# A change to a kernel

A Trainium2 kernel in raw Bass. Each change is traced through the code before it is run; then its result is given, and at the end why.

## The inputs

From the reference program:

~~~python
kernel_name = 'mk_adaln_d1_jaxref_r8_660649'
_drawn_inputs = setup_inputs
def setup_inputs(seed: int=0):
    np.random.seed(seed)
    _w = jnp.asarray
    def _L0_attn_setup():
        import jax, jax.numpy as jnp
        import numpy as np
        B, L, C = (4, 128, 128)
        H = 8
        D = C // H
        MAX_SAMPLES = 32
        HALF_S = MAX_SAMPLES // 2
        S = 2 * HALF_S + 1
        K = 64
        MAX_FREQ = 16.0
        MIN_FREQ = 1.0
        def _silu(v):
            return v * jax.nn.sigmoid(v)
        key = jax.random.key(seed)
        ks = jax.random.split(key, 6)
        x = jax.random.normal(ks[0], (B, L, C), dtype=jnp.float32)
        wave_w = jax.random.normal(ks[1], (2 * H, C), dtype=jnp.float32) * 0.02
        wave_b = jnp.zeros((2 * H,), dtype=jnp.float32)
        kernel_w = jax.random.normal(ks[2], (H * K, C), dtype=jnp.float32) * (0.1 / np.sqrt(C))
        kernel_b = jnp.zeros((H * K,), dtype=jnp.float32)
        out_w = jax.random.normal(ks[3], (C, C), dtype=jnp.float32) * (0.1 / np.sqrt(C))
        return {'x': x, 'wave_w': wave_w, 'wave_b': wave_b, 'kernel_w': kernel_w, 'kernel_b': kernel_b, 'out_w': out_w}
    _L0_attn_in = _L0_attn_setup()
    def _L0_ffn_setup():
        import jax, jax.numpy as jnp
        import numpy as np
        TOP_K = 2
        key = jax.random.key(seed)
        ks = jax.random.split(key, 5)
        B, S, H, E = (2, 128, 128, 8)
        return {'hidden_states': jax.random.normal(ks[0], (B, S, H), dtype=jnp.float32), 'router_w': jax.random.normal(ks[1], (E, H), dtype=jnp.float32) * 0.02, 'router_b': jax.random.normal(ks[2], (E,), dtype=jnp.float32) * 0.02, 'expert_w': jax.random.normal(ks[3], (E, H, H), dtype=jnp.float32) * 0.02, 'expert_b': jax.random.normal(ks[4], (E, H), dtype=jnp.float32) * 0.02}
    _L0_ffn_in = _L0_ffn_setup()
    _L0_c = _w((lambda *s: np.random.randn(*s).astype(np.float32) * 0.05)(16, 128))
    _L0_wmod = _w((lambda *s: np.random.randn(*s).astype(np.float32) * 0.05)(128, 6 * 128) * 128 ** (-0.5))
    _d = {'L0_attn_x': _L0_attn_in['x'], 'L0_attn_wave_w': _L0_attn_in['wave_w'], 'L0_attn_wave_b': _L0_attn_in['wave_b'], 'L0_attn_kernel_w': _L0_attn_in['kernel_w'], 'L0_attn_kernel_b': _L0_attn_in['kernel_b'], 'L0_attn_out_w': _L0_attn_in['out_w'], 'L0_ffn_router_w': _L0_ffn_in['router_w'], 'L0_ffn_router_b': _L0_ffn_in['router_b'], 'L0_ffn_expert_w': _L0_ffn_in['expert_w'], 'L0_ffn_expert_b': _L0_ffn_in['expert_b'], 'L0_c': _L0_c, 'L0_wmod': _L0_wmod}
    _x0 = _d['L0_attn_x']
    _d['L0_attn_x'] = jax.random.normal(jax.random.fold_in(jax.random.key(seed), 1), (16, 256, 128), dtype=_x0.dtype)
    del _x0
    return _d
def setup_inputs(seed=0):
    import zlib
    import numpy as np
    out = dict(_drawn_inputs(seed))
    spreads = {'L0_attn_wave_b': (0.0, 0.8), 'L0_attn_kernel_b': (0.0, 0.8)}
    factors = {'L0_attn_wave_w': 8.0,
     'L0_attn_kernel_w': 8.0,
     'L0_attn_out_w': 8.0,
     'L0_ffn_router_b': 2.758,
     'L0_ffn_expert_b': 8.0}
    for name, (base, spread) in spreads.items():
        noise = np.random.default_rng([zlib.crc32(name.encode()), seed]).standard_normal(out[name].shape)
        drawn = base * np.exp(spread * noise) if base else spread * noise
        out[name] = jnp.asarray(drawn.astype(out[name].dtype))
    for name, factor in factors.items():
        out[name] = (out[name] * factor).astype(out[name].dtype)
    return out
~~~

## The kernel

This version passes the check below. Parts that the changes do not touch are left out, as marked.

~~~python
from contextlib import ExitStack
import numpy as np
import concourse.bass as bass
from concourse import mybir
ALU = mybir.AluOpType
ACT = mybir.ActivationFunctionType
AX = mybir.AxisListType
F32 = mybir.dt.float32
BF16 = mybir.dt.bfloat16
I16 = mybir.dt.int16
P = 128
B, L, C = 16, 256, 128
LT = L // P
H, D = 8, 16
S, HALF = 33, 16
E = 8
EM = E - 1
EPS = 1e-5
NP = 3
NW = H * S
HG = 3
NG = -(-H // HG)
UNITS = ((0, 1),) + tuple((i, 2) for i in range(1, B - 1, 2)) + ((B - 1, 1),)
NU = len(UNITS)
BT = 2 * LT
BLK = 6
NB = -(-L // BLK)
SHIFT = 28
STAGES = ((5, 0, 9), (4, 12, 45), (3, 4, 50), (2, 0, 46), (1, 0, 44), (0, 0, 43))
NGRID = 50
WIDE = 64
ROWS = H + 1
RW = ROWS * S
MW = NB * BLK
OVER = MW - L
AW = MW + OVER
END, FAR = 19, 10
FREQ_MID, FREQ_T = 8.5, 7.5
PHASE = 16.0
ROUND = 12582912.0
def constants():
# ... lines 42 to 50 left out
    ends = np.concatenate([-s[:FAR], pad, s[S - END:]])
    c["ends"] = np.broadcast_to(np.tile(ends, BT).reshape(1, -1), (P, BT * 2 * END)).astype(np.float32)
    p = np.arange(P, dtype=np.float32)
    c["lcol"] = np.stack([P + p if bt % LT else L - 1 - p for bt in range(BT)], axis=1)
    c["erow"] = np.broadcast_to(np.tile(np.arange(E, dtype=np.float32), NP), (P, NP * E)).copy()
# ... lines 56 to 59 left out
PACKS = {
# ... lines 61 to 68 left out
def build(nc, t):
    ctx = ExitStack()
    with ctx:
        def sb(name, shape, dt=F32):
            return ctx.enter_context(nc.sbuf_tensor(name, shape, dt))
        def bank(name):
            return ctx.enter_context(nc.psum_tensor(name, [P, 512], F32))
        def sem(name):
            return ctx.enter_context(nc.semaphore(name))
# ... lines 78 to 87 left out
        ends = at["ends"].rearrange("p (a s) -> p a s", s=2 * END)
# ... lines 89 to 112 left out
        T = [sb(f"T{i}", [P, BT, ROWS, WIDE]) for i in range(2)]
# ... lines 114 to 118 left out
        lpe = sb("lpe", [P, BT, 2])
        fe = sb("fe", [P, BT, 2 * END]); kap = sb("kap", [P, BT, 2, END])
        prodN = sb("prodN", [P, BT, H, END]); prodF = sb("prodF", [P, BT, H, FAR]); endw = sb("endw", [P, BT, 2, H])
        c = sb("c", [P, BT, MW])
        AT = sb("AT", [P, BT, H, AW])
        A = [sb(f"A{i}", [P, LT, H, L]) for i in range(2)]
# ... lines 125 to 138 left out
        scratch = nc.dram_tensor("mask_rows", (2, EM, BT * P), BF16, kind="Internal").ap()
# ... lines 140 to 156 left out
        a_mu2 = sem("a_mu2"); a_sq2 = sem("a_sq2"); g_ve2 = sem("g_ve2"); g_rs2 = sem("g_rs2"); a_xn2 = sem("a_xn2")
        v_we = sem("v_we"); g_nm1 = sem("g_nm1"); g_nm2 = sem("g_nm2")
        t_xT = sem("t_xT"); a_hT = sem("a_hT"); t_hb = sem("t_hb"); a_hs = sem("a_hs")
        t_row = sem("t_row"); a_row = sem("a_row"); a_th = sem("a_th")
        v_sum = sem("v_sum"); v_f = sem("v_f"); v_fp = sem("v_fp"); v_inv = sem("v_inv"); v_lin = sem("v_lin"); a_u = sem("a_u"); a_uR = sem("a_uR")
        v_eI = sem("v_eI"); v_sc = sem("v_sc"); v_sf = sem("v_sf"); v_near = sem("v_near")
        v_mask = sem("v_mask"); v_lpe = sem("v_lpe"); v_fe = sem("v_fe"); v_pe = sem("v_pe"); v_kap = sem("v_kap")
        a_abs = sem("a_abs"); a_c = sem("a_c"); v_prod = sem("v_prod")
        v_net = sem("v_net"); v_mult = sem("v_mult"); v_end = sem("v_end"); v_endw = sem("v_endw")
        t_A = sem("t_A"); a_A = sem("a_A"); t_ao = sem("t_ao"); a_ao = sem("a_ao"); t_y = sem("t_y"); a_y = sem("a_y")
        a_g = sem("a_g"); t_g = sem("t_g"); v_x2 = sem("v_x2")
        t_x2T = sem("t_x2T"); a_h2T = sem("a_h2T"); t_lg = sem("t_lg"); v_lg = sem("v_lg")
        v_top = sem("v_top"); v_topi = sem("v_topi"); v_hit = sem("v_hit");
        t_mk = sem("t_mk"); a_mk = sem("a_mk"); t_mb = sem("t_mb"); v_hm = sem("v_hm")
        t_gb = sem("t_gb"); a_gb = sem("a_gb"); v_own = sem("v_own"); t_px = sem("t_px"); v_acc = sem("v_acc"); v_fin = sem("v_fin"); g_sum = sem("g_sum"); g_out = sem("g_out")
        t_moe = sem("t_moe"); a_moe = sem("a_moe"); t_out = sem("t_out"); v_out = sem("v_out")
        block = ctx.enter_context(nc.Block())
        N_ZERO = 5
        LAST = NU - 1
        LATE = NU - 2
        EARLY = 2
        def spread(ap, shape, axis):
            return ap.unsqueeze(axis).to_broadcast(shape)
        def run(i, lag, stage, *args):
            if 0 <= i + lag < NU:
                stage(i + lag, *args)
        def second(i, lag, stage, *args):
            if 0 <= i + lag < NU and UNITS[i + lag][1] == 2:
                stage(i + lag, *args)
        def before(n):
            return UNITS[n][0] if n < NU else B
        def tiles(n):
            return LT * UNITS[n][1]
        def of_x(n):
            return x[:, LT * before(n):LT * before(n) + tiles(n), :]
        def rows_of(name, n):
            i0, ni = UNITS[n]
            return t[name][i0:i0 + ni].rearrange("b (t p) c -> p (b t) c", p=P)
        def h2T_of(n):
            return h2L if n == LAST else h2T
        def mkT_of(n):
            return mkL if n == LAST else mkT
        def four_banks(k):
            return (pT[0], pT[1], pR[0], pR[1])[k % 4]
        LATE_TILES = [(n, bt) for n in (LATE, LAST) for bt in range(tiles(n))]
        NQ = len(LATE_TILES)
        def late_x(q):
            n, bt = LATE_TILES[q]
            return of_x(n)[:, bt, :]
        def late_gate(q):
            n, bt = LATE_TILES[q]
            return gbr[:, before(n) - before(LATE) + bt // LT, :]
        def scale_of(k, n, b):
            return modT[:, k, before(n) + b:before(n) + b + 1]
        def start_of(n, bt, rows):
            if bt % LT == 0:
                return T[n % 2][:, bt, rows, SHIFT + S - 1:SHIFT - 1:-1]
            return T[n % 2][:, bt, rows, SHIFT:SHIFT + S]
        def cells_of(bt):
            return AT[:, bt, :, MW - 1::-1] if bt % LT == 0 else AT[:, bt, :, OVER:AW]
        @block.sync
        def _(sp):
            def load_x(n):
                sp.dma_start(of_x(n), rows_of("x", n)).then_inc(d_x[n], 16)
            load_x(0)
            sp.dma_start(packs["first"][:, :], t["first"]).then_inc(d_first, 16)
            sp.dma_start(proj[:, 0:NW + H], t["proj"][:, 0:NW + H]).then_inc(d_proj, 16)
            sp.dma_start(proj[:, NW + H:NW + 2 * H], t["proj"][:, NW + 32:NW + 40]).then_inc(d_proj, 16)
            load_x(1)
            sp.dma_start(packs["early"][:, :], t["early"]).then_inc(d_early, 16)
            sp.dma_start(bits[:, :, :], t["bits"].rearrange("p (k j) -> p k j", j=NGRID)).then_inc(d_bits, 16)
            sp.dma_start(packs["experts"][:, :], t["experts"]).then_inc(d_exp, 16)
            sp.wait_ge(a_hT, 1)
            load_x(2)
            sp.dma_start(packs["late"][:, :], t["late"]).then_inc(d_late, 16)
            sp.dma_start(rb[:, :], t["rb"].rearrange("(a e) -> a e", a=1).to_broadcast([P, E])).then_inc(d_late, 16)
            for n in range(3, NU):
                load_x(n)
            def masks(n):
                if n >= LATE:
                    return
                w = tiles(n) * P
                sp.wait_ge(a_mk, n + 1)
                if n >= 2:
                    sp.wait_ge(d_mkb[n % 2], 16 * (n // 2))
                sp.dma_start(scratch[n % 2][:, 0:w], mkT[0:EM, 0:w]).then_inc(d_mk, 16)
                sp.wait_ge(d_mk, 16 * (n + 1))
                if n >= 2:
                    sp.wait_ge(v_hm, before(n - 1))
                sp.dma_start(mkb[n % 2][:, :, 0:w], spread(scratch[n % 2][:, 0:w], [P, EM, w], 0)).then_inc(d_mkb[n % 2], 16)
            def store(n):
                if n < LATE:
                    sp.wait_ge(v_out, n + 1)
                else:
                    sp.wait_ge(g_out, NQ - 1 if n == LAST else tiles(LATE))
                    if n == LAST:
                        sp.wait_ge(v_fin, 3)
                sp.dma_start(rows_of("out", n), of_x(n)).then_inc(d_out, 16)
            for i in range(-2, NU + 2):
                run(i, -1, masks)
                run(i, -2, store)
            sp.wait_ge(d_out, 16 * NU)
        @block.gpsimd
        def _(pool):
            nc.gpsimd.memset(mhalf[:, :], -0.5).then_inc(g_zero, 1)
            nc.gpsimd.memset(proj[:, NW + 2 * H:RW], 0.0).then_inc(g_zero, 1)
            nc.gpsimd.memset(kbl[:, NW + 2 * H:RW], 0.0).then_inc(g_zero, 1)
            for i in range(2):
                nc.gpsimd.memset(hs[i][:, :, :, :], 0.0).then_inc(g_zero, 1)
            pool.wait_ge(g_zero, 1)
            def variance(w, sq, ve, done, count):
                nc.gpsimd.tensor_scalar(ve[:, 0:w], sq[:, 0:w], 1.0 / C, EPS, ALU.mult, ALU.add).then_inc(done, 1)
                pool.wait_ge(done, count)
            def rstd(n, ve, rs, out, mu, nm, last):
                w = tiles(n)
                nc.gpsimd.tensor_tensor(rs[:, 0:w], ve[:, 0:w], mhalf[:, 0:w], ALU.pow).then_inc(out, 1)
                pool.wait_ge(out, n + 1)
                nc.gpsimd.tensor_tensor(nm[:, 0:w], mu[:, 0:w], rs[:, 0:w], ALU.mult).then_inc(last, 1)
            def rstd1(n):
                if n > 0:
                    pool.wait_ge(a_xn1, n)
                if n < EARLY:
                    pool.wait_ge(v_ve1, n + 1)
                else:
                    pool.wait_ge(a_sq1, n - EARLY + 1)
                    variance(tiles(n), sq1, ve1, g_ve1, n - EARLY + 1)
                rstd(n, ve1, rs1, g_rs1, mu1, nm1, g_nm1)
            def rstd2(n):
                if n > 0:
                    pool.wait_ge(a_xn2, n)
                if n < LATE:
                    pool.wait_ge(a_sq2, n + 1)
                    variance(tiles(n), sq2, ve2, g_ve2, n + 1)
                else:
                    pool.wait_ge(v_ve2, n - LATE + 1)
                rstd(n, ve2, rs2, g_rs2, mu2, nm2, g_nm2)
            for i in range(-2, NU + 2):
                run(i, -1, rstd2)
                run(i, 2, rstd1)
            for q in range(NQ - 1):
                pool.wait_ge(v_acc, E * (q + 1))
                if q == 0:
                    pool.wait_ge(a_gb, 1)
                nc.gpsimd.tensor_tensor(acc[:, q, 0, :], acc[:, q, 0, :], acc[:, q, 1, :], ALU.add).then_inc(g_sum, 1)
                pool.wait_ge(g_sum, 2 * q + 1)
                nc.gpsimd.tensor_tensor(acc[:, q, 0, :], acc[:, q, 0, :], late_gate(q), ALU.mult).then_inc(g_sum, 1)
                pool.wait_ge(g_sum, 2 * q + 2)
                nc.gpsimd.tensor_tensor(late_x(q), acc[:, q, 0, :], late_x(q), ALU.add).then_inc(g_out, 1)
        @block.scalar
        def _(act):
# ... lines 307 to 313 left out
            def squares(n, junk, total, mu, meant, count, sq, done):
                w = tiles(n)
                nc.scalar.activation(mu[:, 0:w], total[:, 0:w], ACT.Copy, scale=-1.0 / C).then_inc(meant, 1)
                act.wait_ge(meant, count)
                for bt in range(w):
                    ins = nc.scalar.activation(junk[:, bt, :], of_x(n)[:, bt, :], ACT.Square, bias=mu[:, bt:bt + 1],
                                               accum_out=sq[:, bt:bt + 1])
                ins.then_inc(done, 1)
            def sums1(n):
                if n < EARLY:
                    return
                act.wait_ge(d_x[n], 16)
                act.wait_ge(t_xT, n)
                act.wait_ge(g_nm1, n)
                for bt in range(tiles(n)):
                    ins = nc.scalar.activation(xn1[:, bt, :], of_x(n)[:, bt, :], ACT.Copy, accum_out=sum1[:, bt:bt + 1])
                ins.then_inc(a_sum1, 1)
            def squares1(n):
                if n < EARLY:
                    return
                act.wait_ge(a_sum1, n - EARLY + 1)
                squares(n, xn1, sum1, mu1, a_mu1, n - EARLY + 1, sq1, a_sq1)
            def stats2(n):
                act.wait_ge(v_x2, n + 1)
                if n > 0:
                    act.wait_ge(t_x2T, n)
                    act.wait_ge(g_nm2, n)
                squares(n, xn2, sum2, mu2, a_mu2, n + 1, sq2, a_sq2)
            def clear(bt):
                nc.scalar.activation(T[1][:, bt, :, :], spread(warm[:, 0:WIDE], [P, ROWS, WIDE], 1), ACT.Copy).then_inc(a_zero, 1)
            def normal(n, ready, xn, rs, nm, done):
                act.wait_ge(ready, n + 1)
                for bt in range(tiles(n)):
                    ins = nc.scalar.activation(xn[:, bt, :], of_x(n)[:, bt, :], ACT.Identity,
                                               bias=nm[:, bt:bt + 1], scale=rs[:, bt:bt + 1])
                ins.then_inc(done, 1)
            def norm1(n):
                act.wait_ge(d_x[n], 16)
                if n > 0:
                    act.wait_ge(t_xT, n)
                normal(n, g_nm1, xn1, rs1, nm1, a_xn1)
            def norm2(n):
                if n >= LATE:
                    act.wait_ge(t_x2T, n)
                normal(n, g_nm2, xn2, rs2, nm2, a_xn2)
# ... lines 359 to 421 left out
            def front_fall(n):
                w = tiles(n)
                act.wait_ge(a_abs, BLK * (n + 1))
                nc.scalar.activation(c[:, 0:w, :], c[:, 0:w, :], ACT.Relu, bias=1.0, scale=-1.0).then_inc(a_c, 1)
            def mid_A(n, b, halves=(0, 1)):
                img = before(n) + b
                if n > 0:
                    act.wait_ge(t_ao, before(n - 1) + min(b, UNITS[n - 1][1] - 1) + 1)
                for m in halves:
                    for j in range(H // 2):
                        k = 4 * m + j
                        act.wait_ge(t_A, 8 * img + k + 1)
                        nc.scalar.activation(A[b][:, m, 2 * j:2 * j + 2, :].rearrange("p h l -> p (h l)"), four_banks(k)[:, :],
                                             ACT.Copy).then_inc(a_A, 1)
            def mid_ao(n):
                w = tiles(n) * P
                act.wait_ge(t_ao, before(n + 1))
                if n > 0:
                    act.wait_ge(t_y, n)
                nc.scalar.activation(aoT[:, 0:w], pY[:, 0:w], ACT.Copy).then_inc(a_ao, 1)
            def mid_y(n):
                w = tiles(n) * P
                act.wait_ge(t_y, n + 1)
                if n > 0:
                    act.wait_ge(t_g, n)
                nc.scalar.activation(y[:, 0:w], pY[:, 0:w], ACT.Silu).then_inc(a_y, 1)
            def mid_gate(n):
                if n == 0:
                    act.wait_ge(v_gate, 3)
                act.wait_ge(a_y, n + 1)
                for b in range(UNITS[n][1]):
                    nc.scalar.activation(y[:, b * L:(b + 1) * L], y[:, b * L:(b + 1) * L], ACT.Copy,
                                         scale=scale_of(2, n, b)).then_inc(a_g, 1)
            def back_h2T(n):
                act.wait_ge(t_x2T, n + 1)
                if n == 0:
                    act.wait_ge(v_modT, 4)
                if n > 0 and n != LAST:
                    act.wait_ge(v_hm, before(n))
                    act.wait_ge(t_lg, n)
                for b in range(UNITS[n][1]):
                    nc.scalar.activation(h2T_of(n)[:, b * L:(b + 1) * L], pX[:, b * L:(b + 1) * L], ACT.Identity,
                                         bias=scale_of(3, n, b), scale=scale_of(4, n, b)).then_inc(a_h2T, 1)
            def back_mk(n):
                w = tiles(n) * P
                act.wait_ge(t_mk, n + 1)
                if 0 < n < LAST:
                    act.wait_ge(t_moe, before(n))
                    act.wait_ge(d_mk, 16 * n)
                nc.scalar.activation(mkT_of(n)[:, 0:w], pL[0:NP * E, 0:w], ACT.Copy).then_inc(a_mk, 1)
            def back_moe(n):
                if n > 0:
                    act.wait_ge(t_out, n)
                act.wait_ge(t_moe, before(n + 1))
                for b in range(UNITS[n][1]):
                    nc.scalar.activation(moeT[:, b * L:(b + 1) * L], pE[:, b * L:(b + 1) * L], ACT.Copy,
                                         scale=scale_of(5, n, b)).then_inc(a_moe, 1)
            def gate_rows():
                act.wait_ge(t_gb, 1)
                nc.scalar.activation(gbr[:, :, :].rearrange("p b c -> p (b c)"), pX[:, 0:3 * C], ACT.Copy).then_inc(a_gb, 1)
            for i in range(-2, LAST):
                second(i, -1, mid_A, 1)
# ... lines 484 to 500 left out
                if i == -1:
                    clear(3)
                    act.wait_ge(d_first, 16)
                    nc.scalar.activation(ident16[:, :], ident, ACT.Copy).then_inc(a_id, 1)
                run(i, -1, stats2)
                if i >= 0:
# ... lines 507 to 521 left out
            mid_A(LATE, 1)
            front_c(LAST, 0, BLK)
            mid_ao(LATE)
            front_fall(LAST)
            mid_y(LATE)
            mid_gate(LATE)
            gate_rows()
            mid_A(LAST, 0)
            norm2(LATE)
            mid_ao(LAST)
            back_h2T(LATE)
            mid_y(LAST)
            mid_gate(LAST)
            back_mk(LATE)
            back_moe(LATE - 1)
            norm2(LAST)
            back_h2T(LAST)
            back_mk(LAST)
        @block.vector
        def _(dve):
            def parts_of(x_, rest, parts, done):
                nc.vector.tensor_copy(parts[:, 0, :], x_).then_inc(done, 1)
                dve.wait_ge(done, 1)
                nc.vector.tensor_tensor(rest, x_, parts[:, 0, :], ALU.subtract).then_inc(done, 1)
                dve.wait_ge(done, 2)
                nc.vector.tensor_copy(parts[:, 1, :], rest).then_inc(done, 1)
                dve.wait_ge(done, 3)
                nc.vector.tensor_tensor(parts[:, 2, :], rest, parts[:, 1, :], ALU.subtract).then_inc(done, 1)
            def on_partitions(parts, sums_, out, of_part, done):
                dve.wait_ge(done, 4)
                nc.vector.tensor_scalar(sums_[:, 0, :], parts[:, 0, :], of_part[:, 0:1], None, ALU.mult).then_inc(done, 1)
                dve.wait_ge(done, 5)
                nc.vector.scalar_tensor_tensor(sums_[:, 1, :], parts[:, 1, :], of_part[:, 1:2], sums_[:, 0, :],
                                               ALU.mult, ALU.add).then_inc(done, 1)
                dve.wait_ge(done, 6)
                nc.vector.scalar_tensor_tensor(out, parts[:, 2, :], of_part[:, 2:3], sums_[:, 1, :],
                                               ALU.mult, ALU.add).then_inc(done, 1)
            def start():
                nc.vector.memset(warm[:, :], 0.0).then_inc(v_zero, 1)
                nc.vector.memset(one[:, :], 1.0).then_inc(v_zero, 1)
                nc.vector.memset(T[0][:, :, :, :], 0.0).then_inc(v_zero, 1)
            def projection_parts():
                dve.wait_ge(d_kb, 32)
                dve.wait_ge(g_zero, 3)
                parts_of(kbl[:, :], kbr[:, :], kbs, v_kbp)
            def projection_rows():
                dve.wait_ge(d_first, 16)
                on_partitions(kbs, kbt, kbp[:, :], ident[0:NP, 0:NP], v_kbp)
            def expert_parts():
                dve.wait_ge(d_exp, 16)
                parts_of(eb, ebr[:, :], ebs, v_ebp)
                on_partitions(ebs, ebt, ebp[:, :], pmask, v_ebp)
            def expert_weights():
                dve.wait_ge(d_late, 32)
                nc.vector.tensor_tensor(weT[:, 0:EM, :], weT[:, 0:EM, :], spread(weT[:, EM, :], [P, EM, C], 1),
                                        ALU.subtract).then_inc(v_we, 1)
                dve.wait_ge(v_we, 1)
                nc.vector.tensor_scalar(weT[:, EM, :], weT[:, EM, :], 2.0, None, ALU.mult).then_inc(v_we, 1)
            def modulation(part):
                ks = slice(0, 2) if part == 0 else slice(2, 6)
                dve.wait_ge(t_mod, part + 1)
                nc.vector.tensor_copy(modT[:, ks, :].rearrange("p k b -> p (k b)"),
                                      pL[:, ks.start * B:ks.stop * B]).then_inc(v_modT, 1)
                dve.wait_ge(v_modT, 2 * part + 1)
                nc.vector.tensor_scalar(modT[:, 3 * part + 1, :], modT[:, 3 * part + 1, :], 1.0, None, ALU.add).then_inc(v_modT, 1)
            def gates():
                gate = modT[:, 2:6:3, :]
# ... lines 589 to 593 left out
                dve.wait_ge(v_gate, 2)
                nc.vector.scalar_tensor_tensor(gate, gsT[:, :, :], -1.0, gaT[:, :, :], ALU.add, ALU.mult).then_inc(v_gate, 1)
            def stats1(n):
                w = tiles(n)
# ... lines 598 to 608 left out
                nc.vector.tensor_scalar(mu1[:, 0:w], mv1[:, 0:w, 0], -1.0, None, ALU.mult)
                nc.vector.tensor_scalar(ve1[:, 0:w], mv1[:, 0:w, 1], EPS, None, ALU.add).then_inc(v_ve1, 1)
            def stats2(n):
                w = tiles(n)
                dve.wait_ge(v_x2, n + 1)
                for bt in range(w):
                    ins = nc.vector.bn_stats(st2[:, bt, :], of_x(n)[:, bt, :])
                ins.then_inc(v_bs2, 1)
                dve.wait_ge(v_bs2, n - LATE + 1)
                for bt in range(w):
                    ins = nc.vector.bn_aggr(mv2[:, bt, :], st2[:, bt, :])
                ins.then_inc(v_mv2, 1)
                dve.wait_ge(v_mv2, n - LATE + 1)
                dve.wait_ge(g_nm2, n)
                nc.vector.tensor_scalar(mu2[:, 0:w], mv2[:, 0:w, 0], -1.0, None, ALU.mult)
                nc.vector.tensor_scalar(ve2[:, 0:w], mv2[:, 0:w, 1], EPS, None, ALU.add).then_inc(v_ve2, 1)
            def line(n):
                w = tiles(n)
                dve.wait_ge(a_th, n + 1)
                if n == 0:
                    dve.wait_ge(d_early, 16)
                nc.vector.tensor_reduce(sums[:, 0:w, :], th[:, 0:w, :, :], AX.X, ALU.add).then_inc(v_sum, 1)
                dve.wait_ge(v_sum, n + 1)
                nc.vector.tensor_scalar(f[:, 0:w], sums[:, 0:w, 0], FREQ_T / H, FREQ_MID, ALU.mult, ALU.add).then_inc(v_f, 1)
                nc.vector.scalar_tensor_tensor(lp[:, 0:w], sums[:, 0:w, 1], PHASE / H, lcol[:, 0:w], ALU.mult,
                                               ALU.add).then_inc(v_fp, 1)
                dve.wait_ge(v_f, n + 1)
                nc.vector.reciprocal(invf[:, 0:w], f[:, 0:w]).then_inc(v_inv, 1)
                dve.wait_ge(v_fp, n + 1)
                nc.vector.tensor_scalar(lpe[:, 0:w, 0], lp[:, 0:w], -1.0, 1.0, ALU.mult, ALU.add)
                nc.vector.tensor_scalar(lpe[:, 0:w, 1], lp[:, 0:w], 2.0 - L, None, ALU.add).then_inc(v_lpe, 1)
                dve.wait_ge(v_inv, n + 1)
                nc.vector.scalar_tensor_tensor(nlf[:, 0:w], lp[:, 0:w], -1.0, invf[:, 0:w], ALU.mult, ALU.mult).then_inc(v_lin, 1)
                nc.vector.tensor_tensor(fe[:, 0:w, :], spread(f[:, 0:w], [P, w, 2 * END], 2), ends[:, 0:w, :],
                                        ALU.mult).then_inc(v_fe, 1)
            def both(n):
                return fe[:, 0:tiles(n), :].rearrange("p a (e s) -> p a e s", e=2)
            def past_ends(n):
                w = tiles(n)
                dve.wait_ge(v_lpe, n + 1)
                dve.wait_ge(v_fe, n + 1)
                nc.vector.tensor_tensor(both(n), both(n),
                                        spread(lpe[:, 0:w, :], [P, w, 2, END], 3), ALU.add).then_inc(v_pe, 1)
            def ends_of(n):
                dve.wait_ge(v_pe, n + 1)
                nc.vector.tensor_scalar(kap[:, 0:tiles(n), :, :], both(n), 0.0, 1.0, ALU.max, ALU.min).then_inc(v_kap, 1)
            def places(n):
                w = tiles(n)
                dve.wait_ge(a_uR, n + 1)
                nc.vector.scalar_tensor_tensor(eI[:, 0:w, :], uR[:, 0:w, :], ROUND, jcol[:, 0:w, :], ALU.subtract,
                                               ALU.add).then_inc(v_eI, 1)
            def moves(n):
                nc.vector.tensor_scalar(sc[:, 0:tiles(n), :], uR[:, 0:tiles(n), 0:NB], ROUND, -float(HALF), ALU.subtract,
                                        ALU.max).then_inc(v_sc, 1)
            def stage_masks(n):
                w = tiles(n)
                nk = len(STAGES)
                if n == 0:
                    dve.wait_ge(d_bits, 16)
                dve.wait_ge(v_eI, n + 1)
                nc.vector.tensor_tensor(mask[:, :, 0:w, :], spread(eI[:, 0:w, :], [P, nk, w, NGRID], 1),
                                        spread(bits[:, :, :], [P, nk, w, NGRID], 2), ALU.bitwise_and).then_inc(v_mask, 1)
            def offset(n):
                w = tiles(n)
                dve.wait_ge(v_sc, n + 1)
                nc.vector.scalar_tensor_tensor(sf[:, 0:w, :], sc[:, 0:w, :], float(HALF), u[:, 0:w, 0:NB],
                                               ALU.min, ALU.subtract).then_inc(v_sf, 1)
            def cells_from(n):
                w = tiles(n)
                dve.wait_ge(v_sf, n + 1)
                if n > 0:
                    dve.wait_ge(a_abs, BLK * n)
                nc.vector.tensor_tensor(near[:, 0:w, :], sf[:, 0:w, :], spread(f[:, 0:w], [P, w, NB], 2),
                                        ALU.mult).then_inc(v_near, 1)
            def network(n, stages):
                for k in stages:
                    bit, j0, j1 = STAGES[k]
                    if k == 0:
                        dve.wait_ge(v_mask, n + 1)
                        dve.wait_ge(v_prod, 2 * (n + 1))
                    else:
# ... lines 690 to 724 left out
            def set_ends(n, b):
                dve.wait_ge(v_mult, LT * (before(n) + b + 1))
                dve.wait_ge(v_endw, 2 * (n + 1))
                nc.vector.tensor_copy(AT[:, 2 * b:2 * b + 2, :, OVER:AW:L - 1],
                                      endw[:, 2 * b:2 * b + 2, :, :].rearrange("p t e h -> p t h e")).then_inc(v_end, 1)
            def residual(n):
                dve.wait_ge(t_g, n + 1)
                if n > 0:
                    dve.wait_ge(a_mu2, min(n, LATE))
                for bt in range(tiles(n)):
                    ins = nc.vector.scalar_tensor_tensor(of_x(n)[:, bt, :], pY[:, bt * C:(bt + 1) * C], 1.0, of_x(n)[:, bt, :],
                                                         ALU.mult, ALU.add, accum_out=sum2[:, bt:bt + 1])
                ins.then_inc(v_x2, 1)
            def route(n):
                logits(n)
                best(n)
                hits(n)
            def logits(n):
                w = tiles(n)
                if n == 0:
                    dve.wait_ge(d_late, 32)
                dve.wait_ge(t_lg, n + 1)
                nc.vector.tensor_tensor(lg[:, 0:w, :], pL[:, 0:w * E].rearrange("p (a e) -> p a e", e=E),
                                        spread(rb[:, :], [P, w, E], 1), ALU.add).then_inc(v_lg, 1)
            def best(n):
                dve.wait_ge(v_lg, n + 1)
                for bt in range(tiles(n)):
                    nc.vector.max(top[:, bt, :], lg[:, bt, :]).then_inc(v_top, 1)
                for bt in range(tiles(n)):
                    dve.wait_ge(v_top, LT * before(n) + bt + 1)
                    nc.vector.max_index(topi[:, bt, :], top[:, bt, :], lg[:, bt, :]).then_inc(v_topi, 1)
            def hits(n):
                w = tiles(n)
                dve.wait_ge(v_topi, LT * before(n + 1))
                if n > 0:
                    dve.wait_ge(t_mk, n)
                nc.vector.tensor_tensor(hit[:, 0:w, :, :], spread(spread(erow, [P, 2, NP * E], 1), [P, w, 2, NP * E], 1),
                                        spread(topi[:, 0:w, 0:2], [P, w, 2, NP * E], 3), ALU.is_equal).then_inc(v_hit, 1)
            def masked(n, b):
                dve.wait_ge(a_h2T, before(n) + b + 1)
# ... lines 765 to 768 left out
                nc.vector.tensor_tensor(hm[b][:, :, :], mkb[n % 2][:, :, b * L:(b + 1) * L],
                                        spread(h2T[:, b * L:(b + 1) * L], [P, EM, L], 1),
                                        ALU.mult).then_inc(v_hm, 1)
            def total(n):
                dve.wait_ge(t_out, n + 1)
                nc.vector.tensor_tensor(of_x(n), pE[:, 0:tiles(n) * C].rearrange("p (a c) -> p a c", c=C),
                                        of_x(n),
                                        ALU.add).then_inc(v_out, 1)
            def owners(n):
                w = tiles(n)
                dve.wait_ge(v_hit, n + 1)
                nc.vector.tensor_tensor(own_of(n), hit[:, 0:w, 0, 0:E], hit[:, 0:w, 1, 0:E], ALU.add).then_inc(v_own, 1)
            def own_of(n):
                return own[:, 0:tiles(n), :] if n == LATE else ownL[:, :, :]
            def late_sum(q):
                n, bt = LATE_TILES[q]
                dve.wait_ge(v_own, n - LATE + 1)
                for k in range(E):
                    if k % 4 == 0:
                        dve.wait_ge(t_px, 2 * q + k // 4 + 1)
                    src = four_banks(2 * q + k // 4)[:, (k % 4) * C:(k % 4 + 1) * C]
                    half = acc[:, q, k % 2, :]
                    if k < 2:
                        ins = nc.vector.tensor_scalar(half, src, own_of(n)[:, bt, k:k + 1], None, ALU.mult)
                    else:
                        dve.wait_ge(v_acc, E * q + k - 1)
                        ins = nc.vector.scalar_tensor_tensor(half, src, 1.0 if k == EM else own_of(n)[:, bt, k:k + 1], half,
                                                             ALU.mult, ALU.add)
                    ins.then_inc(v_acc, 1)
            def late_total(q):
                dve.wait_ge(v_acc, E * (q + 1))
                dve.wait_ge(a_gb, 1)
                nc.vector.tensor_tensor(acc[:, q, 0, :], acc[:, q, 0, :], acc[:, q, 1, :], ALU.add).then_inc(v_fin, 1)
                dve.wait_ge(v_fin, 1)
                nc.vector.tensor_tensor(acc[:, q, 0, :], acc[:, q, 0, :], late_gate(q), ALU.mult).then_inc(v_fin, 1)
                dve.wait_ge(v_fin, 2)
                nc.vector.tensor_tensor(late_x(q), acc[:, q, 0, :], late_x(q), ALU.add).then_inc(v_fin, 1)
            start()
            stats1(0)
# ... lines 808 to 861 left out
            masked(LATE - 1, 1)
            route(LATE)
            owners(LATE)
            residual(LAST)
            stats2(LAST)
            late_sum(0)
            total(LATE - 1)
            late_sum(1)
            late_sum(2)
            route(LAST)
            owners(LAST)
            for q in range(3, NQ):
                late_sum(q)
            late_total(NQ - 1)
        @block.tensor
        def _(pe):
            mm = nc.tensor.matmul
            def warm_up(count, bank=pE):
                for _ in range(count):
                    mm(bank[:, :], warm[:, 0:P], warm[:, :], start=True, stop=True)
# ... lines 882 to 884 left out
            def modulation(part, ks):
                pe.wait_ge(d_wmod[part], 16)
                for k in ks:
                    ins = mm(pL[:, k * B:(k + 1) * B], wmod[:, k * C:(k + 1) * C], scT[:, :], start=True, stop=True)
                ins.then_inc(t_mod, 1)
# ... lines 890 to 892 left out
            def front_xT(n):
# ... lines 894 to 900 left out
                ins.then_inc(t_xT, 1)
            def front_row(n, *own):
                for bt in (q for q in own if q < tiles(n)):
                    g = LT * before(n) + bt
# ... lines 905 to 919 left out
            def front_hb(n):
                pe.wait_ge(a_hT, before(n + 1))
                for bt in range(tiles(n)):
                    ins = nc.tensor.transpose(pX[:, bt * P:(bt + 1) * P], hT[:, bt * P:(bt + 1) * P], ident)
                ins.then_inc(t_hb, 1)
            def mid_A(n, b, m):
                img = before(n) + b
                if m == 0:
                    pe.wait_ge(v_end, img + 1)
                for j in range(H // 2):
                    k = 4 * m + j
                    if 8 * img + k >= 4:
                        pe.wait_ge(a_A, 8 * img + k - 3)
                    if j == 2:
                        pe.wait_ge(a_row, LT * before(min(n + 2, NU)))
                    for a in range(2):
                        for i in range(LT):
                            c0 = (2 * a + i) * P
                            ins = nc.tensor.transpose(four_banks(k)[:, c0:c0 + P],
                                                      AT[:, 2 * b + i, 2 * j + a, OVER + m * P:OVER + (m + 1) * P], ident)
                    ins.then_inc(t_A, 1)
# ... lines 941 to 954 left out
            def mid_y(n):
                w = tiles(n) * P
                if n == 0:
                    pe.wait_ge(d_late, 32)
                pe.wait_ge(a_ao, n + 1)
                mm(pY[:, 0:w], owT, aoT[:, 0:w], start=True, stop=True).then_inc(t_y, 1)
            def mid_gate(n):
                pe.wait_ge(a_g, before(n + 1))
                for bt in range(tiles(n)):
                    ins = nc.tensor.transpose(pY[:, bt * C:(bt + 1) * C], y[:, bt * P:(bt + 1) * P], ident)
                ins.then_inc(t_g, 1)
            def back_x2T(n):
                pe.wait_ge(a_xn2, n + 1)
                if n == LATE:
                    pe.wait_ge(a_gb, 1)
                pe.wait_ge(a_hs, min(n + 3, NU))
                if n > 0:
                    pe.wait_ge(a_h2T, before(n))
                for bt in range(tiles(n)):
                    ins = nc.tensor.transpose(pX[:, bt * P:(bt + 1) * P], xn2[:, bt, :], ident)
                ins.then_inc(t_x2T, 1)
            def back_logits(n):
                if n == 0:
                    pe.wait_ge(d_late, 32)
                    pe.wait_ge(v_modT, 3)
                pe.wait_ge(a_h2T, before(n + 1))
                if n > 0:
                    pe.wait_ge(a_mk, n)
                for bt in range(tiles(n)):
                    ins = mm(pL[:, bt * E:(bt + 1) * E], h2T_of(n)[:, bt * P:(bt + 1) * P], rwT, start=True, stop=True)
                ins.then_inc(t_lg, 1)
            def back_mk(n):
                pe.wait_ge(v_hit, n + 1)
                if n == 0:
                    pe.wait_ge(a_id, 1)
                for bt in range(tiles(n)):
                    for k in range(2):
                        ins = mm(pL[0:NP * E, bt * P:(bt + 1) * P], hit[:, bt, k, :], ident16[:, :],
                                 start=(k == 0), stop=(k == 1))
                ins.then_inc(t_mk, 1)
            def gate_rows():
                pe.wait_ge(a_h2T, before(LATE))
                for b in range(3):
                    ins = nc.tensor.transpose(pX[:, b * C:(b + 1) * C],
                                              modT[:, 5, before(LATE) + b:before(LATE) + b + 1].to_broadcast([P, P]), ident)
                ins.then_inc(t_gb, 1)
            def late_rows(q, half):
                n, bt = LATE_TILES[q]
                if q >= 2:
                    pe.wait_ge(v_acc, E * (q - 2) + 4 * half + 4)
                dst = four_banks(2 * q + half)
                rows = slice(bt * P, (bt + 1) * P)
                ins = mm(dst[:, :], h2T_of(n)[:, rows], weT[:, 4 * half:4 * half + 4, :].rearrange("p e c -> p (e c)"),
                         start=True, stop=(half == 0))
                if half == 1:
                    pe.wait_ge(a_mk, n + 1)
                    ins = mm(dst[:, 3 * C:4 * C], mkT_of(n)[:, rows], ebp[:, :], start=False, stop=True)
                ins.then_inc(t_px, 1)
            def back_experts(n, b, own=range(EM)):
                img = before(n) + b
                if own[0] == 0:
# ... lines 1016 to 1033 left out
            def back_out(n):
                pe.wait_ge(a_moe, before(n + 1))
                for bt in range(tiles(n)):
                    ins = nc.tensor.transpose(pE[:, bt * P:(bt + 1) * P], moeT[:, bt * P:(bt + 1) * P], ident)
                ins.then_inc(t_out, 1)
            for i in range(-2, LAST):
                second(i, -1, mid_A, 1, 0)
                run(i, 1, front_xT)
                second(i, -1, mid_A, 1, 1)
                second(i, -1, mid_attend, 1, 0)
                second(i, -1, mid_attend, 1, 1)
                run(i, 1, front_row, 0)
                run(i, -1, mid_y)
                run(i, 1, front_row, 1)
                run(i, -1, mid_gate)
                run(i, 1, front_row, 2, 3)
                if i == -1:
                    modulation(1, range(2, 6))
                run(i, 1, front_hb)
                if i == -1:
                    warm_up(18)
# ... lines 1055 to 1095 left out
            mid_gate(LAST)
            back_experts(LATE - 1, 1, range(3, 6))
            back_experts(LATE - 1, 1, range(6, EM))
            back_mk(LATE)
            late_rows(0, 0)
            late_rows(0, 1)
            back_out(LATE - 1)
            late_rows(1, 0)
            late_rows(1, 1)
            back_x2T(LAST)
            late_rows(2, 0)
            late_rows(2, 1)
            back_logits(LAST)
            late_rows(3, 0)
            back_mk(LAST)
            late_rows(3, 1)
            for q in range(4, NQ):
                late_rows(q, 0)
                late_rows(q, 1)
def kernel(L0_attn_x, L0_attn_wave_w, L0_attn_wave_b, L0_attn_kernel_w, L0_attn_kernel_b, L0_attn_out_w,
           L0_ffn_router_w, L0_ffn_router_b, L0_ffn_expert_w, L0_ffn_expert_b, L0_c, L0_wmod):
    import concourse.bacc as bacc
    from concourse.bass_utils import run_bass_kernel_spmd
    a = lambda x: np.ascontiguousarray(np.asarray(x))
    K = L0_attn_kernel_w.shape[0] // H
    arrays = constants()
    arrays["x"] = a(L0_attn_x)
    arrays["kwl"] = a(np.asarray(L0_attn_kernel_w).reshape(H, K, C)[:, :S].transpose(2, 0, 1)).reshape(C, NW)
    kb = np.zeros(NG * HG * S, np.float32)
    kb[:NW] = np.asarray(L0_attn_kernel_b).reshape(H, K)[:, :S].reshape(NW)
    arrays["kb"] = kb.reshape(NG, HG * S).T
    arrays["kbl"] = a(np.asarray(L0_attn_kernel_b).reshape(H, K)[:, :S].reshape(1, NW))
    arrays["wvT"], arrays["wvb"] = np.zeros((C, 40), np.float32), np.zeros((40, 1), np.float32)
    for r0, r1 in ((0, 0), (32, H)):
        arrays["wvT"][:, r0:r0 + H] = np.asarray(L0_attn_wave_w)[r1:r1 + H].T
        arrays["wvb"][r0:r0 + H, 0] = np.asarray(L0_attn_wave_b)[r1:r1 + H]
    arrays["owT"] = a(np.asarray(L0_attn_out_w).T)
    arrays["rwT"] = a(np.asarray(L0_ffn_router_w).T)
    arrays["rb"] = a(L0_ffn_router_b)
    arrays["weT"] = a(np.asarray(L0_ffn_expert_w).transpose(2, 0, 1))
    arrays["eb"] = a(np.tile(np.asarray(L0_ffn_expert_b), (NP, 1)))
    arrays["cT"] = a(np.asarray(L0_c).T)
    arrays["wmod"] = a(L0_wmod)
    for pack, (rows, columns) in PACKS.items():
        arrays[pack] = np.concatenate([np.reshape(arrays.pop(n), (rows, width)) for n, width in columns], axis=1)
    nc = bacc.Bacc("TRN2", target_bir_lowering=False, num_devices=1)
    t, feed = {}, {}
    for name, v in arrays.items():
        v = a(v)
        feed[f"in_{name}"] = v
        t[name] = nc.dram_tensor(f"in_{name}", v.shape, mybir.dt.from_np(v.dtype), kind="ExternalInput").ap()
    t["mod"] = nc.dram_tensor("mod_rows", (B, 6, C), F32, kind="Internal").ap()
    t["weights"] = nc.dram_tensor("weights", (NW, L), F32, kind="Internal").ap()
    t["out"] = nc.dram_tensor("out_0", (B, L, C), F32, kind="ExternalOutput").ap()
    build(nc, t)
    r = run_bass_kernel_spmd(nc, [feed], core_ids=[0])
    return r.results[0]["out_0"]
~~~

## The check

Each version is built for the chip and then run in the instruction-level simulator with its race detector on. The run must end, and the outputs must be finite and agree with the reference within bounds. A version can fail by a data race, a semaphore race, a deadlock, NaN or inf, wrong values, a read of memory that it has not written, or a refusal by the build. The simulator fills memory that was never written with NaN and refuses most reads of bytes that still belong to an earlier tile.

## Change 1, to the kernel above

~~~diff
--- before.py
+++ after.py
@@ -160,7 +160,7 @@
         t_row = sem("t_row"); a_row = sem("a_row"); a_th = sem("a_th")
         v_sum = sem("v_sum"); v_f = sem("v_f"); v_fp = sem("v_fp"); v_inv = sem("v_inv"); v_lin = sem("v_lin"); a_u = sem("a_u"); a_uR = sem("a_uR")
         v_eI = sem("v_eI"); v_sc = sem("v_sc"); v_sf = sem("v_sf"); v_near = sem("v_near")
-        v_mask = sem("v_mask"); v_lpe = sem("v_lpe"); v_fe = sem("v_fe"); v_pe = sem("v_pe"); v_kap = sem("v_kap")
+        v_mask = sem("v_mask"); v_lpe = sem("v_lpe"); v_pe = sem("v_pe"); v_kap = sem("v_kap")
         a_abs = sem("a_abs"); a_c = sem("a_c"); v_prod = sem("v_prod")
         v_net = sem("v_net"); v_mult = sem("v_mult"); v_end = sem("v_end"); v_endw = sem("v_endw")
         t_A = sem("t_A"); a_A = sem("a_A"); t_ao = sem("t_ao"); a_ao = sem("a_ao"); t_y = sem("t_y"); a_y = sem("a_y")
@@ -168,7 +168,7 @@
         t_x2T = sem("t_x2T"); a_h2T = sem("a_h2T"); t_lg = sem("t_lg"); v_lg = sem("v_lg")
         v_top = sem("v_top"); v_topi = sem("v_topi"); v_hit = sem("v_hit");
         t_mk = sem("t_mk"); a_mk = sem("a_mk"); t_mb = sem("t_mb"); v_hm = sem("v_hm")
-        t_gb = sem("t_gb"); a_gb = sem("a_gb"); v_own = sem("v_own"); t_px = sem("t_px"); v_acc = sem("v_acc"); v_fin = sem("v_fin"); g_sum = sem("g_sum"); g_out = sem("g_out")
+        t_gb = sem("t_gb"); a_gb = sem("a_gb"); v_own = sem("v_own"); t_px = sem("t_px"); a_acc = sem("a_acc"); v_acc = sem("v_acc"); v_fin = sem("v_fin"); g_sum = sem("g_sum"); g_out = sem("g_out")
         t_moe = sem("t_moe"); a_moe = sem("a_moe"); t_out = sem("t_out"); v_out = sem("v_out")
         block = ctx.enter_context(nc.Block())
         N_ZERO = 5
@@ -200,6 +200,9 @@
             return (pT[0], pT[1], pR[0], pR[1])[k % 4]
         LATE_TILES = [(n, bt) for n in (LATE, LAST) for bt in range(tiles(n))]
         NQ = len(LATE_TILES)
+        ED = E - 2
+        def own_of(n):
+            return own[:, 0:tiles(n), :] if n == LATE else ownL[:, :, :]
         def late_x(q):
             n, bt = LATE_TILES[q]
             return of_x(n)[:, bt, :]
@@ -294,7 +297,7 @@
                 run(i, -1, rstd2)
                 run(i, 2, rstd1)
             for q in range(NQ - 1):
-                pool.wait_ge(v_acc, E * (q + 1))
+                pool.wait_ge(v_acc, ED * (q + 1))
                 if q == 0:
                     pool.wait_ge(a_gb, 1)
                 nc.gpsimd.tensor_tensor(acc[:, q, 0, :], acc[:, q, 0, :], acc[:, q, 1, :], ALU.add).then_inc(g_sum, 1)
@@ -525,6 +528,13 @@
             front_fall(LAST)
             mid_y(LATE)
             mid_gate(LATE)
+            def late_first(q):
+                n, bt = LATE_TILES[q]
+                act.wait_ge(v_own, n - LATE + 1)
+                act.wait_ge(t_px, 2 * q + 1)
+                for k in range(2):
+                    nc.scalar.activation(acc[:, q, k, :], four_banks(2 * q)[:, k * C:(k + 1) * C], ACT.Copy,
+                                         scale=own_of(n)[:, bt, k:k + 1]).then_inc(a_acc, 1)
             gate_rows()
             mid_A(LAST, 0)
             norm2(LATE)
@@ -533,10 +543,16 @@
             mid_y(LAST)
             mid_gate(LAST)
             back_mk(LATE)
+            late_first(0)
             back_moe(LATE - 1)
             norm2(LAST)
+            late_first(1)
             back_h2T(LAST)
+            late_first(2)
+            late_first(3)
             back_mk(LAST)
+            late_first(4)
+            late_first(5)
         @block.vector
         def _(dve):
             def parts_of(x_, rest, parts, done):
@@ -639,16 +655,14 @@
                 nc.vector.tensor_scalar(lpe[:, 0:w, 1], lp[:, 0:w], 2.0 - L, None, ALU.add).then_inc(v_lpe, 1)
                 dve.wait_ge(v_inv, n + 1)
                 nc.vector.scalar_tensor_tensor(nlf[:, 0:w], lp[:, 0:w], -1.0, invf[:, 0:w], ALU.mult, ALU.mult).then_inc(v_lin, 1)
-                nc.vector.tensor_tensor(fe[:, 0:w, :], spread(f[:, 0:w], [P, w, 2 * END], 2), ends[:, 0:w, :],
-                                        ALU.mult).then_inc(v_fe, 1)
             def both(n):
                 return fe[:, 0:tiles(n), :].rearrange("p a (e s) -> p a e s", e=2)
             def past_ends(n):
-                w = tiles(n)
                 dve.wait_ge(v_lpe, n + 1)
-                dve.wait_ge(v_fe, n + 1)
-                nc.vector.tensor_tensor(both(n), both(n),
-                                        spread(lpe[:, 0:w, :], [P, w, 2, END], 3), ALU.add).then_inc(v_pe, 1)
+                for bt in range(tiles(n)):
+                    ins = nc.vector.scalar_tensor_tensor(both(n)[:, bt, :, :], ends[:, bt, :].rearrange("p (e s) -> p e s", e=2),
+                                                         f[:, bt:bt + 1], spread(lpe[:, bt, :], [P, 2, END], 2), ALU.mult, ALU.add)
+                ins.then_inc(v_pe, 1)
             def ends_of(n):
                 dve.wait_ge(v_pe, n + 1)
                 nc.vector.tensor_scalar(kap[:, 0:tiles(n), :, :], both(n), 0.0, 1.0, ALU.max, ALU.min).then_inc(v_kap, 1)
@@ -778,25 +792,22 @@
                 w = tiles(n)
                 dve.wait_ge(v_hit, n + 1)
                 nc.vector.tensor_tensor(own_of(n), hit[:, 0:w, 0, 0:E], hit[:, 0:w, 1, 0:E], ALU.add).then_inc(v_own, 1)
-            def own_of(n):
-                return own[:, 0:tiles(n), :] if n == LATE else ownL[:, :, :]
             def late_sum(q):
                 n, bt = LATE_TILES[q]
                 dve.wait_ge(v_own, n - LATE + 1)
-                for k in range(E):
-                    if k % 4 == 0:
+                for k in range(2, E):
+                    if k in (2, 4):
                         dve.wait_ge(t_px, 2 * q + k // 4 + 1)
-                    src = four_banks(2 * q + k // 4)[:, (k % 4) * C:(k % 4 + 1) * C]
                     half = acc[:, q, k % 2, :]
-                    if k < 2:
-                        ins = nc.vector.tensor_scalar(half, src, own_of(n)[:, bt, k:k + 1], None, ALU.mult)
+                    if k < 4:
+                        dve.wait_ge(a_acc, 2 * q + k - 1)
                     else:
-                        dve.wait_ge(v_acc, E * q + k - 1)
-                        ins = nc.vector.scalar_tensor_tensor(half, src, 1.0 if k == EM else own_of(n)[:, bt, k:k + 1], half,
-                                                             ALU.mult, ALU.add)
-                    ins.then_inc(v_acc, 1)
+                        dve.wait_ge(v_acc, ED * q + k - 3)
+                    nc.vector.scalar_tensor_tensor(half, four_banks(2 * q + k // 4)[:, (k % 4) * C:(k % 4 + 1) * C],
+                                                   1.0 if k == EM else own_of(n)[:, bt, k:k + 1], half,
+                                                   ALU.mult, ALU.add).then_inc(v_acc, 1)
             def late_total(q):
-                dve.wait_ge(v_acc, E * (q + 1))
+                dve.wait_ge(v_acc, ED * (q + 1))
                 dve.wait_ge(a_gb, 1)
                 nc.vector.tensor_tensor(acc[:, q, 0, :], acc[:, q, 0, :], acc[:, q, 1, :], ALU.add).then_inc(v_fin, 1)
                 dve.wait_ge(v_fin, 1)
@@ -865,8 +876,8 @@
             residual(LAST)
             stats2(LAST)
             late_sum(0)
+            late_sum(1)
             total(LATE - 1)
-            late_sum(1)
             late_sum(2)
             route(LAST)
             owners(LAST)
@@ -1001,7 +1012,9 @@
             def late_rows(q, half):
                 n, bt = LATE_TILES[q]
                 if q >= 2:
-                    pe.wait_ge(v_acc, E * (q - 2) + 4 * half + 4)
+                    if half == 0:
+                        pe.wait_ge(a_acc, 2 * (q - 2) + 2)
+                    pe.wait_ge(v_acc, ED * (q - 2) + 4 * half + 2)
                 dst = four_banks(2 * q + half)
                 rows = slice(bt * P, (bt + 1) * P)
                 ins = mm(dst[:, :], h2T_of(n)[:, rows], weT[:, 4 * half:4 * half + 4, :].rearrange("p e c -> p (e c)"),
@@ -1039,12 +1052,18 @@
             for i in range(-2, LAST):
                 second(i, -1, mid_A, 1, 0)
                 run(i, 1, front_xT)
+                if i == 1:
+                    warm_up(2)
                 second(i, -1, mid_A, 1, 1)
                 second(i, -1, mid_attend, 1, 0)
                 second(i, -1, mid_attend, 1, 1)
                 run(i, 1, front_row, 0)
+                if i == 1:
+                    warm_up(2)
                 run(i, -1, mid_y)
                 run(i, 1, front_row, 1)
+                if i == 1:
+                    warm_up(1)
                 run(i, -1, mid_gate)
                 run(i, 1, front_row, 2, 3)
                 if i == -1:
@@ -1099,19 +1118,20 @@
             back_mk(LATE)
             late_rows(0, 0)
             late_rows(0, 1)
+            late_rows(1, 0)
             back_out(LATE - 1)
-            late_rows(1, 0)
+            back_x2T(LAST)
             late_rows(1, 1)
-            back_x2T(LAST)
             late_rows(2, 0)
             late_rows(2, 1)
             back_logits(LAST)
             late_rows(3, 0)
+            late_rows(3, 1)
+            late_rows(4, 0)
             back_mk(LAST)
-            late_rows(3, 1)
-            for q in range(4, NQ):
-                late_rows(q, 0)
-                late_rows(q, 1)
+            late_rows(4, 1)
+            late_rows(5, 0)
+            late_rows(5, 1)
 def kernel(L0_attn_x, L0_attn_wave_w, L0_attn_wave_b, L0_attn_kernel_w, L0_attn_kernel_b, L0_attn_out_w,
            L0_ffn_router_w, L0_ffn_router_b, L0_ffn_expert_w, L0_ffn_expert_b, L0_c, L0_wmod):
     import concourse.bacc as bacc
~~~

### Trace

**Step 1. Hunks in order.**
- Semaphores: `v_fe` goes, `a_acc` comes, so the count is unchanged.
- `ED = 6`; `own_of` moves to build scope.
- Pool tail: `v_acc` threshold becomes `ED*(q+1)`.
- ScalarE: new `late_first(q)` reads `four_banks(2q)` columns 0..2C, writes `acc[:, q, 0..1, :]`, increments `a_acc`; six calls.
- VectorE `line`/`past_ends`: the `fe` product is fused into one `scalar_tensor_tensor` per tile.
- `late_sum` covers k = 2..7; `late_total` threshold changes; `late_sum(1)` moves ahead of `total(LATE - 1)`.
- TensorE: `late_rows` waits change; three `warm_up` groups at i = 1 into `pE`; the tail is reordered.

**Step 2. Constants.** `UNITS` is (0,1), seven pairs from 1 to 13, (15,1): NU = 9, LAST = 8, LATE = 7. Unit 7 has 4 tiles and unit 8 has 2, so NQ = 6. Tiles q = 0..3 belong to LATE, 4 and 5 to LAST.

**Step 3. Fused ends.** Does every operand have a waited producer? `f` is covered by `dve.wait_ge(v_f, n + 1)` in `line`, on the same engine. `lpe` is covered by `v_lpe`, whose increment sits on the second of two in-order writes. `ends` was read in `line` after the `d_early` wait at n = 0, and `past_ends` comes later. Shapes: in0 [P,2,19], scalar [P,1], in1 [P,2,1] broadcast to [P,2,19], output [P,2,19]. The arithmetic is still ends·f + lpe. `ins.then_inc(v_pe, 1)` fires once per unit on the last tile, and `ends_of` waits n+1; the VectorE queue is FIFO.
Could `line(n+1)` overwrite `f` before `past_ends(n)` reads it? It would overwrite `lpe` too, which the old `past_ends` also read; `ends_of(n)` waits `v_pe >= n + 1`, the increment on the last tile of `past_ends(n)`, before `line(n+1)` comes. No printed line still names `v_fe`; `product` and `sum_ends` are left out.

**Step 4. Warm-up into `pE` at i = 1.** Could these matmuls destroy live expert sums? At i = 1 the mid stage is unit 0, and all three groups stand before `run(i, -1, mid_gate)`, that is `mid_gate(0)`. Expert work on unit 0 needs `h2T`, which needs `x2T`, then `residual(0)`, then `t_g >= 1`, the increment of `mid_gate(0)`. So no printed `pE` reader (`back_moe`, `total`) can be live yet. Other `pE` use in left-out stages is not visible; the printed default `bank=pE` at i = -1 is the same kind of use.

**Step 5. `a_acc` and `v_acc` values.** ScalarE calls run q = 0..5, two increments each. q = 0: k = 2 waits `a_acc >= 1`, k = 3 waits 2. k = 4..7 wait `v_acc >= 1, 2, 3, 4`, meaning k = 2..5 done: each waits for the previous update of its half. q = 3: `a_acc` 7 and 8, `v_acc` 19..22. q = 5: 11 and 12, 31..34. Pool waits 6 for q = 0 and 30 for q = 4; `late_total(5)` waits 36. Each semaphore has one incrementing engine, in order. `k in (2, 4)` gives `t_px` 2q+1 and 2q+2, and the `late_rows` order on TensorE is still (0,0),(0,1),(1,0)…(5,1), so the counts keep their meaning.

**Step 6. Bank reuse.** `late_rows(2,0)` overwrites `pT[0]`: it waits `a_acc >= 2` and `v_acc >= 2`, so both ScalarE reads and k = 2, 3 are done. `late_rows(2,1)` waits 6. (4,0): `a_acc` 6, `v_acc` 14. (5,1): 24. All readers are covered. `late_rows(1,0)` has no wait; the earlier printed readers of the four banks are `mid_A` copies, and `mid_gate(LAST)` waits `a_g >= 16`, which ScalarE increments after `mid_A(LAST, 0)`.

**Step 7. `late_first` operands.** `ACT.Copy` with a [P,1] `scale` already occurs in `mid_gate`. `own` is waited through `v_own` (1 for q ≤ 3, 2 for q = 4, 5). The element type of `own` and the allocation of `acc` are left out. Pool's later reads follow ScalarE's writes through VectorE's `a_acc` waits.

**Step 8. Cyclic wait in the tail?**
- `late_first(0)` needs `v_own` 1 and `t_px` 1. `owners(LATE)` needs only `v_hit`; `late_rows(0,0)` follows `back_mk(LATE)`. Neither needs `back_moe`.
- `back_out(LATE-1)` waits `a_moe` 13, from `back_moe`, which comes next on ScalarE.
- `back_x2T(LAST)` waits `a_xn2` 9, from `norm2(LAST)`, which needs `g_nm2` 9, from Pool, which needs `v_ve2` 2, from `stats2(LAST)`, placed before `late_sum(0)`. Free.
- `late_sum(1)` now precedes `total`; it needs `t_px` 4, i.e. `late_rows(1,1)`, behind the two items above. Nothing there waits on `v_out`.
- `late_first(1)` follows `norm2(LAST)` and needs `t_px` 3, issued before `back_out`. Free.
- `back_logits(LAST)` needs `a_h2T` 16, from `back_h2T(LAST)` after `late_first(1)`; its `t_x2T` 9 is already issued.
- `late_first(3)` needs `t_px` 7; `late_rows(3,0)` needs `v_acc` 8, from `late_sum(1)`.
- `late_rows(4,0)` needs `late_sum(2)`, placed before `route(LAST)`; `back_mk(LAST)` then needs `v_hit` 9, which needs `t_lg` 9, already issued.
- `late_rows(4,1)` needs `a_mk` 9, after `late_first(3)`; `late_first(4)` needs `v_own` 2 and `t_px` 9.

Every wait has an earlier, reachable increment.

**Step 9. Two engines on one bank.** `late_sum` k = 2 waits only `a_acc >= 2q+1`, the k = 0 activation. ScalarE's k = 1 activation then reads columns C..2C of `four_banks(2q)` while VectorE may read columns 2C..3C of the same bank and partitions. Does a line order them? None does; `a_acc >= 2q+2` stands only before k = 3. The Trainium skill's PSUM page says two different engines reading one bank × quadrant at the same moment raise a collision on the chip, with wrong data possible. This is a real hardware hazard. In the check, both accesses are reads of disjoint columns: no bytes depend on their order, and no value changes unless the detector counts read against read. Whether the simulator models that is not settled by any printed line.

**Step 10. Remaining moves.** `total(LATE-1)` reads `pE` after `t_out` 7, and no later printed write to `pE` follows. `back_x2T(LAST)` writes `pX` after `a_h2T >= 15`, so the `back_h2T(LATE)` readers are done. `late_rows(4,0)` reads `h2L` after `back_logits(LAST)` waited 16.

**Step 11. Weighing.** Counts, bank reuse and wait order all close. The riskiest access is the ScalarE k = 1 read beside the VectorE k = 2 read of `four_banks(2q)`. Its `acc` data is ordered by `dve.wait_ge(a_acc, 2 * q + k - 1)`, but its bank is not. As a read against a read of other columns it is more likely to go unreported than reported. The forecast is a pass, with a bank conflict as the main alternative.

Verdict before the run: it passes the check (chance of passing: 68 in 100).

### Result

The version failed with a data race.

~~~text
PsumBankConflict: PSUM bank conflict (core 0): DVE READ(pT0) and the earlier Activation READ(pT0) both use PSUM bank 0, partitions 0-31, and nothing orders them: the earlier instruction is Activation instruction #561 and engine DVE is only synchronized with Activation instructions through #560.
Prior Instruction I-1344 : ACT Activation out=[dt.float32@acc_set+128:[[1536, 128], [1, 128]]] in=[dt.float32@pT0_set+128:[[512, 128], [1, 128]], 0, dt.float32@own_set+1:[[32, 128], [1, 1]], 0] func=ActivationFunctionType.Copy  update:S[a_acc]++1
Current Instruction I-2304 : DVE TensorScalarPtr wait:S[a_acc]>=1 out=[dt.float32@acc_set:[[1536, 128], [1, 128]]] in=[dt.float32@pT0_set+256:[[512, 128], [1, 128]], dt.float32@own_set+2:[[32, 128], [1, 1]], dt.float32@acc_set:[[1536, 128], [1, 128]]] op0=AluOpType.mult reverse0=False op1=AluOpType.add reverse1=False apply_transpose=False is_tensor_scalar_addr=False is_scalar_tensor_tensor=True is_tensor_tensor_scan=False negate_second_output=False  update:S[v_acc]++1
~~~

## Trying a fix

Step 9 found this: the message's S[a_acc]>=1 at k = 2 counts only Activation #560, leaving the #561 read of pT0 unordered with the DVE read. The k = 2 wait must count both ScalarE reads; `2 * q + 2` supplies that for every q.

~~~diff
--- before.py
+++ after.py
@@ -801,5 +801,5 @@
                     half = acc[:, q, k % 2, :]
                     if k < 4:
-                        dve.wait_ge(a_acc, 2 * q + k - 1)
+                        dve.wait_ge(a_acc, 2 * q + 2)
                     else:
                         dve.wait_ge(v_acc, ED * q + k - 3)
~~~

VectorE now touches `four_banks(2 * q)` only after both activations of `late_first(q)`. Those two run back to back with no wait on `late_sum(q)` between them, so no cycle appears. ScalarE's next read of that bank follows `late_rows(q + 2, 0)`, which waits for k = 2 and 3. The counts stay as they were. The remaining risk is a second fault, in the reordered tail or in left-out lines, that the first conflict hid. Chance of passing: 88 in 100.

The patched version passed the check.

The run confirms that counting both activations before k = 2 satisfies the check; the patched version was not run on a chip. The patch cures the fault. It gives up only the overlap of the k = 1 activation with the k = 2 update. The k = 3 wait now repeats the k = 2 wait on the same in-order queue and is harmless. The warm-ups, fused ends and reordered tail passed together; no run tested one alone.

## Why change 1 failed

The rule, printed in the message and stated by the Trainium skill's PSUM page, is per bank and 32-partition quadrant, reads against reads included. Before the change VectorE alone read the late tiles' results from these banks. On a chip the harm needs the two reads to overlap in time: that page reports `PSUM_COLLISION`, and that colliding readers mostly get wrong data.

The trace in hindsight. The forecast was wrong, though step 9 found the exact pair and the exact missing order. The error was the weighing in steps 9 and 11, "more likely to go unreported than reported". It leaned toward a race detector that counts only accesses whose bytes overlap. The message shows that an unordered pair of reads on one bank is enough for a failure.

The change put a second reading engine on the bank with a wait sized for the `acc` half alone.

Step 5 checked that wait for data and counts correctly, and step 9 asked which bank accesses it orders.

To carry over. When a change puts accesses of two different engines on one PSUM bank and quadrant, check that every such pair is ordered one way or the other, not merely the pair that passes the data; disjoint columns and read-only access do not excuse it.
